# A change to a kernel

A Trainium2 kernel in Tile for eight cores. Each change is traced through the code before it is run; then its result is given, and at the end why.

## The inputs

From the reference program:

~~~python
kernel_name = 'mk_adj_preln_d2_adj_r2_b9e55c'
~~~

The reference program's inputs, by name, type and shape, before any split over the cores:

~~~text
x: bfloat16 [5120, 64]
adj: bfloat16 [5120, 5120]
L0_gnn_W_u: bfloat16 [64, 64]
L0_gnn_diag_u: bfloat16 [2048]
L0_gnn_par_u: bfloat16 [2]
L0_gnn_W_i: bfloat16 [64, 64]
L0_gnn_diag_i: bfloat16 [3072]
L0_gnn_par_i: bfloat16 [2]
L0_gnn_ln_gamma: bfloat16 [64]
L0_gnn_ln_beta: bfloat16 [64]
L1_gnn_W: bfloat16 [64, 128]
~~~

## The kernel

This version passes the check below.

~~~python
import concourse.bass as bass
from concourse import mybir
from concourse.masks import make_identity
BF = mybir.dt.bfloat16
F32 = mybir.dt.float32
ALU = mybir.AluOpType
ACTF = mybir.ActivationFunctionType
AX = mybir.AxisListType
GROUPS = [list(range(8))]
P = 128
NT = 40
EPS = 1e-5
def input_shard_spec():
    mesh = ("core_a", "core_b", "hbm")
    return {"adj": (None, mesh), "x": (mesh, None)}
def kernel(tc, ins, outs):
    nc = tc.nc
    adj, x, out = ins["adj"], ins["x"], outs[0]
    PE = mybir.EngineType.PE
    with (
        tc.sbuf_pool(name="sb", bufs=1) as sb,
        tc.sbuf_pool(name="wk", bufs=3) as wk,
        tc.psum_pool(name="ps", bufs=1) as ps,
    ):
        def bank(i, shape, dt, name):
            return ps.tile(shape, dt, offset=i * 2048, name=name)
        xo = sb.tile([P, 5, 64], BF, name="xo")
        nc.sync.dma_start(out=xo[:], in_=x.rearrange("(k p) f -> p k f", p=P))
        nat = sb.tile([P, NT, 640], BF, name="nat")
        src = adj.rearrange("(j p) n -> p j n", p=P)
        edges = [0, 1, 2, 4, 8, 12, 16, 20, 24, 28, 32, 36, 38, 40]
        for a, b in zip(edges, edges[1:]):
            nc.sync.dma_start(out=nat[:, a:b], in_=src[:, a:b])
        dg = sb.tile([NT, P], BF, name="dg")
        nc.scalar.dma_start(out=dg[0:16], in_=ins["L0_gnn_diag_u"].rearrange("(j p) -> j p", p=P))
        nc.scalar.dma_start(out=dg[16:40], in_=ins["L0_gnn_diag_i"].rearrange("(j p) -> j p", p=P))
        wui = sb.tile([P, 64], BF, name="wui")
        nc.scalar.dma_start(out=wui[0:64], in_=ins["L0_gnn_W_u"][:, :])
        nc.scalar.dma_start(out=wui[64:128], in_=ins["L0_gnn_W_i"][:, :])
        par = sb.tile([P, 2], BF, name="par")
        nc.scalar.dma_start(out=par[0:64], in_=ins["L0_gnn_par_u"][:].partition_broadcast(64))
        nc.scalar.dma_start(out=par[64:128], in_=ins["L0_gnn_par_i"][:].partition_broadcast(64))
        w1 = sb.tile([64, P], BF, name="w1")
        nc.scalar.dma_start(out=w1[:], in_=ins["L1_gnn_W"][:, :])
        gam = sb.tile([P, 64], BF, name="gam")
        nc.scalar.dma_start(out=gam[:], in_=ins["L0_gnn_ln_gamma"][:].partition_broadcast(P))
        bet = sb.tile([P, 64], BF, name="bet")
        nc.scalar.dma_start(out=bet[:], in_=ins["L0_gnn_ln_beta"][:].partition_broadcast(P))
        idb = sb.tile([P, P], BF, name="idb")
        make_identity(nc, idb[:])
        epst = sb.tile([P, 1], F32, name="epst")
        nc.vector.memset(epst[:], EPS)
        adjT = sb.tile([P, NT, 5, P], BF, name="adjT")
        eall = sb.tile([P, 8, 5, 64], BF, name="eall")
        rcv1 = [sb.tile([P, 8, 65], BF, name=f"rcv1_{b}") for b in range(5)]
        rcv2 = [sb.tile([P, 8, 64], BF, name=f"rcv2_{b}") for b in range(5)]
        fin = [sb.tile([P, 8, 64], BF, name=f"fin_{b}") for b in range(5)]
        pid = nc.vector.partition_id()
        with tc.manual_schedule(engines={PE}):
            setup = bank(1, [P, 1024], BF, "setup")
            nc.tensor.transpose(setup[:, 0:NT], dg[:], idb[0:NT, 0:NT])
            nc.tensor.transpose(setup[0:64, 64:128], w1[:, 0:64], idb[0:64, 0:64])
            nc.tensor.transpose(setup[0:64, 128:192], w1[:, 64:128], idb[0:64, 0:64])
            mu = sb.tile([P, 2, NT], F32, name="mu")
            nc.vector.memset(mu[:], 0.0)
            nc.vector.tensor_copy(mu[:, 0, 0:16], setup[:, 0:16])
            nc.vector.tensor_copy(mu[:, 1, 16:40], setup[:, 16:40])
            muo = sb.tile([P, 2, 5], F32, name="muo")
            nc.vector.tensor_copy(muo[:], mu[:, :, bass.ds(pid * 5, 5)])
            w1t = sb.tile([P, P], BF, name="w1t")
            nc.vector.memset(w1t[:], 0.0)
            nc.vector.tensor_copy(w1t[0:64, :], setup[0:64, 64:192])
            pp = sb.tile([P, 1], F32, name="pp")
            nc.vector.tensor_mul(pp[:], par[:, 0:1], par[:, 1:2])
            wf = sb.tile([P, 64], F32, name="wf")
            wsum = sb.tile([P, 1], F32, name="wsum")
            nc.vector.tensor_scalar(wf[:], wui[:], pp[:], None, ALU.mult)
            nc.vector.reduce_sum(wsum[:], wf[:], AX.X)
            nc.vector.tensor_scalar(wsum[:], wsum[:], 1.0 / 64, None, ALU.mult)
            wc = sb.tile([P, 64], BF, name="wc")
            nc.vector.tensor_scalar(wc[:], wf[:], wsum[:], None, ALU.subtract)
            def bc(ap):
                return ap.unsqueeze(2).to_broadcast([P, 5, 64])
            s0 = sb.tile([P, 5], F32, name="s0")
            nc.vector.reduce_sum(s0[:], xo[:], AX.X)
            nc.vector.tensor_scalar(s0[:], s0[:], 1.0 / 64, None, ALU.mult)
            xm = sb.tile([P, 5, 64], F32, name="xm")
            nc.vector.tensor_sub(xm[:], xo[:], bc(s0[:]))
            sq = sb.tile([P, 5, 64], F32, name="sq")
            nc.scalar.activation(sq[:], xm[:], ACTF.Square)
            v0 = sb.tile([P, 5], F32, name="v0")
            nc.vector.reduce_sum(v0[:], sq[:], AX.X)
            nc.scalar.activation(v0[:], v0[:], ACTF.Sqrt, bias=epst[:], scale=1.0 / 64)
            r0 = sb.tile([P, 5], F32, name="r0")
            nc.vector.reciprocal(r0[:], v0[:])
            ego = sb.tile([P, 5, 64], F32, name="ego")
            nc.vector.scalar_tensor_tensor(ego[:], xm[:], 0.0, bc(r0[:]), ALU.max, ALU.mult)
            hd = sb.tile([P, 5, 2, 64], BF, name="hd")
            for t in range(2):
                nc.vector.tensor_mul(hd[:, :, t, :], ego[:], bc(muo[:, t, :]))
            em0 = sb.tile([P, 5], F32, name="em0")
            nc.vector.reduce_sum(em0[:], ego[:], AX.X)
            nc.vector.tensor_scalar(em0[:], em0[:], 1.0 / 64, None, ALU.mult)
            egoc = sb.tile([P, 5, 64], F32, name="egoc")
            nc.vector.tensor_sub(egoc[:], ego[:], bc(em0[:]))
            base = sb.tile([P, 5, 64], F32, name="base")
            nc.gpsimd.tensor_add(base[:], ego[:], xo[:])
            nc.gpsimd.tensor_add(base[:], base[:], bet[:].unsqueeze(1).to_broadcast([P, 5, 64]))
            ta = bank(6, [P, 5, 64], F32, "ta")
            def trans(j):
                pt = bank(2 + j % 4, [P, 5, P], BF, f"pt{j}")
                for k in range(5):
                    nc.tensor.transpose(pt[:, k, :], nat[:, j, k * P:(k + 1) * P], idb[:])
                if j % 5 in (1, 3):
                    nc.scalar.copy(adjT[:, j], pt[:])
                else:
                    nc.vector.tensor_copy(adjT[:, j], pt[:])
            def stage_a(j):
                for k in range(5):
                    nc.tensor.matmul(
                        ta[:, k, :], lhsT=nat[:, j, k * P:(k + 1) * P], rhs=eall[:, j // 5, j % 5, :],
                        start=(j == 0 and k == 0), stop=(j == NT - 1), skip_group_check=True)
            for j in range(8):
                trans(j)
            eT = bank(7, [P, 5, P], BF, "eT")
            for k in range(5):
                nc.tensor.transpose(eT[:, k, :], hd[:, k].rearrange("p t f -> p (t f)"), idb[:])
            eTs = sb.tile([P, 5, P], BF, name="eTs")
            nc.vector.tensor_copy(eTs[:], eT[:])
            em = bank(0, [P, 5, 64], F32, "em")
            for k in range(5):
                nc.tensor.matmul(em[:, k, :], lhsT=eTs[:, k, :], rhs=wc[:], start=(k == 0), stop=True,
                                 skip_group_check=True)
            eo = sb.tile([P, 5, 64], BF, name="eo")
            nc.vector.tensor_add(eo[:], em[:], egoc[:])
            with tc.collective(replica_groups=GROUPS, shared_outs=[eall[:]], sems=1) as cc:
                inc = cc.remote_dma_broadcast_einops(
                    eall[:], eo[:], remote_sem=cc.sems[0], repeat="R p k f -> S p R k f")
                cc.wait_inc(cc.sems[0], inc, acquire=[eall[:]])
            na = 0
            for j in range(8, NT):
                trans(j)
                if j >= 16:
                    for _ in range(2):
                        if na < j:
                            stage_a(na)
                            na += 1
            while na < NT:
                stage_a(na)
                na += 1
            tb = sb.tile([P, 5, 65], BF, name="tb")
            nc.vector.memset(tb[:, :, 64:65], 1.0)
            nc.vector.tensor_copy(tb[:, :, 0:64], ta[:])
            x2 = sb.tile([P, 5, 64], F32, name="x2")
            y0 = sb.tile([P, 5, 64], F32, name="y0")
            rdeg = sb.tile([P, 5], F32, name="rdeg")
            u = sb.tile([P, 5, P], BF, name="u")
            nc.gpsimd.memset(u[:], 0.0)
            g = sb.tile([P, 5, 64], BF, name="g")
            y = sb.tile([P, 5, 64], BF, name="y")
            def stage_b(b):
                hs = sb.tile([P, 8, 65], BF, name=f"hs{b}")
                for half in range(2):
                    hp = bank(4 + 2 * (b % 2) + half, [P, 4, 65], F32, f"hp{b}_{half}")
                    for q in range(4):
                        j = 5 * (4 * half + q) + b
                        for k in range(5):
                            nc.tensor.matmul(hp[:, q, :], lhsT=adjT[:, j, k, :], rhs=tb[:, k, :],
                                             start=(q == 0 and k == 0), stop=(k == 4), skip_group_check=True)
                    if half:
                        nc.scalar.copy(hs[:, 4:8, :], hp[:])
                    else:
                        nc.vector.tensor_copy(hs[:, 0:4, :], hp[:])
                return hs
            def chunk_reduce(b):
                cb = bank(b % 3, [P, 512], F32, f"cb{b}")
                for s in range(8):
                    nc.tensor.matmul(cb[:, 0:65], lhsT=idb[:], rhs=rcv1[b][:, s, :], start=(s == 0), stop=(s == 7))
                return cb
            def chunk_ln(b, cb):
                st = wk.tile([P, 8], F32, name="st")
                junk = wk.tile([P, 64], F32, name="junk")
                nc.scalar.activation(junk[:], cb[:, 0:64], ACTF.Square, accum_out=st[:, 0:1])
                nc.scalar.activation(st[:, 1:2], st[:, 0:1], ACTF.Sqrt, bias=epst[:], scale=1.0 / 64)
                nc.vector.reciprocal(st[:, 2:3], st[:, 1:2])
                z = wk.tile([P, 64], F32, name="z")
                nc.vector.scalar_tensor_tensor(z[:], cb[:, 0:64], st[:, 2:3], gam[:], ALU.mult, ALU.mult)
                nc.vector.scalar_tensor_tensor(x2[:, b], z[:], 1.0, base[:, b], ALU.mult, ALU.add,
                                               accum_out=st[:, 3:4])
                nc.vector.tensor_scalar(st[:, 4:5], st[:, 3:4], -1.0 / 64, None, ALU.mult)
                nc.vector.tensor_scalar(u[:, b, 0:64], x2[:, b], st[:, 4:5], 0.0, ALU.add, ALU.max)
                junk2 = wk.tile([P, 64], F32, name="junk2")
                nc.scalar.activation(junk2[:], x2[:, b], ACTF.Square, bias=st[:, 4:5], accum_out=st[:, 5:6])
                nc.scalar.activation(st[:, 6:7], st[:, 5:6], ACTF.Sqrt, bias=epst[:], scale=1.0 / 64)
                nc.vector.reciprocal(st[:, 7:8], st[:, 6:7])
                nc.vector.tensor_scalar(rdeg[:, b:b + 1], cb[:, 64:65], 1.0, None, ALU.add)
                nc.vector.reciprocal(rdeg[:, b:b + 1], rdeg[:, b:b + 1])
                return st
            def chunk_t(b, cb):
                uT = cb[:, 256:320].bitcast(BF)
                nc.tensor.transpose(uT, u[:, b], idb[:])
                us = wk.tile([P, P], BF, name="us")
                nc.vector.tensor_copy(us[:], uT)
                return us
            def chunk_g(b, cb, us, st):
                nc.tensor.matmul(cb[:, 128:256], lhsT=us[:], rhs=w1t[:], start=True, stop=True)
                nc.scalar.activation(g[:, b], cb[:, 192:256], ACTF.Copy, scale=st[:, 7:8])
                nc.vector.scalar_tensor_tensor(y0[:, b], cb[:, 128:192], st[:, 7:8], x2[:, b], ALU.mult, ALU.add)
            acc = {}
            def stage_c(b, ks):
                if b not in acc:
                    acc[b] = bank(3 + b, [P, 8, 64], F32, f"acc{b}")
                for s in range(8):
                    j = 5 * s + b
                    for k in ks:
                        nc.tensor.matmul(acc[b][:, s, :], lhsT=adjT[:, j, k, :], rhs=g[:, k, :],
                                         start=(s == 0 and k == 0), stop=(k == 4), skip_group_check=True)
            with tc.collective(replica_groups=GROUPS, shared_outs=[r[:] for r in rcv1], sems=5) as cc:
                for b in range(5):
                    hs = stage_b(b)
                    inc = cc.remote_dma_broadcast_einops(
                        rcv1[b][:], hs[:], remote_sem=cc.sems[b], rearrange="R p S f -> S p R f")
                    cc.wait_inc(cc.sems[b], inc, acquire=[rcv1[b][:]])
            cbs, sts = {}, {}
            def chunk_all(b):
                cb = chunk_reduce(b)
                st = chunk_ln(b, cb)
                us = chunk_t(b, cb)
                chunk_g(b, cb, us, st)
            for b in range(4):
                chunk_all(b)
            for k in range(2):
                for b in range(5):
                    stage_c(b, [k])
            chunk_all(4)
            with tc.collective(replica_groups=GROUPS, shared_outs=[r[:] for r in rcv2], sems=5) as cc:
                for b in range(5):
                    stage_c(b, [2, 3, 4])
                    ns = sb.tile([P, 8, 64], BF, name=f"ns{b}")
                    nc.vector.tensor_copy(ns[:, 0:4], acc[b][:, 0:4])
                    nc.scalar.copy(ns[:, 4:8], acc[b][:, 4:8])
                    inc = cc.remote_dma_broadcast_einops(
                        rcv2[b][:], ns[:], remote_sem=cc.sems[b], rearrange="R p S f -> S p R f")
                    cc.wait_inc(cc.sems[b], inc, acquire=[rcv2[b][:]])
            with tc.collective(replica_groups=GROUPS, shared_outs=[r[:] for r in fin], sems=5) as cc:
                for b in range(5):
                    nr = bank(b % 3, [P, 64], F32, f"nr{b}")
                    for s in range(8):
                        nc.tensor.matmul(nr[:], lhsT=idb[:], rhs=rcv2[b][:, s, :], start=(s == 0), stop=(s == 7))
                    nc.vector.scalar_tensor_tensor(y[:, b], nr[:], rdeg[:, b:b + 1], y0[:, b], ALU.mult, ALU.add)
                    inc = cc.remote_dma_broadcast_einops(
                        fin[b][:], y[:, b], remote_sem=cc.sems[b], repeat="R p f -> S p R f")
                    cc.wait_inc(cc.sems[b], inc, acquire=[fin[b][:]])
            ov = out.rearrange("(r k p) f -> k p r f", k=5, p=P)
            for b in range(5):
                nc.sync.dma_start(out=ov[b], in_=fin[b][:])
~~~

## The check

Each version is built for the chip and then run in the instruction-level simulator with its race detector on. The run must end, and the outputs must be finite and agree with the reference within bounds. A version can fail by a data race, a semaphore race, a deadlock, NaN or inf, wrong values, a read of memory that it has not written, or a refusal by the build. The simulator fills memory that was never written with NaN and refuses most reads of bytes that still belong to an earlier tile. Tile gives a tile its slot at its first write; tiles of one tag take their slots in the order in which the code first writes them, while other ready work may be reordered; a deadlock over slots is found when the kernel is built.

## Change 1, to the kernel above

~~~diff
--- before.py
+++ after.py
@@ -10,13 +10,56 @@
 P = 128
 NT = 40
 EPS = 1e-5
+LAT = {("PE", "PE"): 0.0, ("DVE", "DVE"): 0.13, ("ACT", "ACT"): 0.05}
+class Plan:
+    def __init__(self):
+        self.ops = []
+    def op(self, engs, deps, fn, prio=0.0, ready=0.0, banks=None, frees=None):
+        o = dict(engs=engs, deps=[d for d in deps if d is not None], fn=fn, prio=prio, ready=ready,
+                 banks=banks, frees=frees, i=len(self.ops))
+        self.ops.append(o)
+        return o
+    def run(self, banks):
+        free = {"PE": 0.0, "DVE": 0.0, "ACT": 0.0}
+        pool = {b: 0.0 for b in banks}
+        left = list(self.ops)
+        while left:
+            best = None
+            for o in left:
+                if any("end" not in d for d in o["deps"]):
+                    continue
+                if o["banks"] and not pool:
+                    continue
+                for eng, dur in o["engs"]:
+                    t = max([o["ready"]] + [d["end"] + LAT.get((d["eng"], eng), 0.18 if eng != "NET" else 0.0)
+                                            for d in o["deps"]])
+                    if o["banks"]:
+                        t = max(t, min(pool.values()))
+                    t = max(t, free.get(eng, 0.0))
+                    flex = dur if len(o["engs"]) > 1 else 0.0
+                    key = (t + flex * 0.5, o["prio"], o["i"])
+                    if best is None or key < best[0]:
+                        best = (key, o, eng, t, dur)
+            _, o, eng, t, dur = best
+            o["eng"], o["start"], o["end"] = eng, t, t + dur
+            if eng in free:
+                free[eng] = t + dur
+            if o["banks"]:
+                b = min(pool, key=pool.get)
+                del pool[b]
+                o["bank"] = b
+            if o["frees"]:
+                pool[o["frees"]["bank"]] = t + dur + 0.18
+            left.remove(o)
+        for o in sorted(self.ops, key=lambda o: o["start"]):
+            o["fn"](o)
 def input_shard_spec():
     mesh = ("core_a", "core_b", "hbm")
     return {"adj": (None, mesh), "x": (mesh, None)}
 def kernel(tc, ins, outs):
     nc = tc.nc
     adj, x, out = ins["adj"], ins["x"], outs[0]
-    PE = mybir.EngineType.PE
+    ET = mybir.EngineType
     with (
         tc.sbuf_pool(name="sb", bufs=1) as sb,
         tc.sbuf_pool(name="wk", bufs=3) as wk,
@@ -24,233 +67,323 @@
     ):
         def bank(i, shape, dt, name):
             return ps.tile(shape, dt, offset=i * 2048, name=name)
+        pl = Plan()
+        V, S, T_ = nc.vector, nc.scalar, nc.tensor
+        dep = mybir.DependencyInfo(mybir.DependencyClass.Sync, mybir.DependencyReason.DATA)
         xo = sb.tile([P, 5, 64], BF, name="xo")
-        nc.sync.dma_start(out=xo[:], in_=x.rearrange("(k p) f -> p k f", p=P))
-        nat = sb.tile([P, NT, 640], BF, name="nat")
-        src = adj.rearrange("(j p) n -> p j n", p=P)
-        edges = [0, 1, 2, 4, 8, 12, 16, 20, 24, 28, 32, 36, 38, 40]
-        for a, b in zip(edges, edges[1:]):
-            nc.sync.dma_start(out=nat[:, a:b], in_=src[:, a:b])
-        dg = sb.tile([NT, P], BF, name="dg")
-        nc.scalar.dma_start(out=dg[0:16], in_=ins["L0_gnn_diag_u"].rearrange("(j p) -> j p", p=P))
-        nc.scalar.dma_start(out=dg[16:40], in_=ins["L0_gnn_diag_i"].rearrange("(j p) -> j p", p=P))
+        nc.sync.dma_start(out=xo[:], in_=x.rearrange("(p k) f -> p k f", p=P))
+        nat = sb.tile([P, 8, 5, 640], BF, name="nat")
+        src = adj.rearrange("(s p k) n -> p s k n", s=8, p=P)
+        def load(j):
+            return nc.sync.dma_start(out=nat[:, j // 5, j % 5], in_=src[:, j // 5, j % 5])
+        NE = 14
+        for j in range(NE):
+            load(j)
+        par = sb.tile([P, 2], BF, name="par")
         wui = sb.tile([P, 64], BF, name="wui")
-        nc.scalar.dma_start(out=wui[0:64], in_=ins["L0_gnn_W_u"][:, :])
-        nc.scalar.dma_start(out=wui[64:128], in_=ins["L0_gnn_W_i"][:, :])
-        par = sb.tile([P, 2], BF, name="par")
-        nc.scalar.dma_start(out=par[0:64], in_=ins["L0_gnn_par_u"][:].partition_broadcast(64))
-        nc.scalar.dma_start(out=par[64:128], in_=ins["L0_gnn_par_i"][:].partition_broadcast(64))
-        w1 = sb.tile([64, P], BF, name="w1")
-        nc.scalar.dma_start(out=w1[:], in_=ins["L1_gnn_W"][:, :])
-        gam = sb.tile([P, 64], BF, name="gam")
-        nc.scalar.dma_start(out=gam[:], in_=ins["L0_gnn_ln_gamma"][:].partition_broadcast(P))
-        bet = sb.tile([P, 64], BF, name="bet")
-        nc.scalar.dma_start(out=bet[:], in_=ins["L0_gnn_ln_beta"][:].partition_broadcast(P))
+        S.dma_start(out=par[0:64], in_=ins["L0_gnn_par_u"][:].partition_broadcast(64))
+        S.dma_start(out=par[64:128], in_=ins["L0_gnn_par_i"][:].partition_broadcast(64))
+        S.dma_start(out=wui[0:64], in_=ins["L0_gnn_W_u"][:, :])
+        S.dma_start(out=wui[64:128], in_=ins["L0_gnn_W_i"][:, :])
+        S.preload_act_table(ACTF.Sqrt)
+        dg = sb.tile([8, 640], BF, name="dg")
+        du, di = ins["L0_gnn_diag_u"], ins["L0_gnn_diag_i"]
+        nc.gpsimd.dma_start(out=dg[0:3, :], in_=du[0:1920].rearrange("(j p) -> j p", j=3))
+        nc.gpsimd.dma_start(out=dg[3:4, 0:128], in_=du[1920:2048].rearrange("(j p) -> j p", j=1))
+        nc.gpsimd.dma_start(out=dg[3:4, 128:640], in_=di[0:512].rearrange("(j p) -> j p", j=1))
+        nc.gpsimd.dma_start(out=dg[4:8, :], in_=di[512:3072].rearrange("(j p) -> j p", j=4))
         idb = sb.tile([P, P], BF, name="idb")
         make_identity(nc, idb[:])
+        mask = sb.tile([P, 2, 5, 8], F32, name="mask")
+        nc.gpsimd.memset(mask[:], 1.0)
+        nc.gpsimd.affine_select(out=mask[:, 0], in_=mask[:, 0], compare_op=ALU.is_gt, fill=0.0, base=2048,
+                                pattern=[[-1, 5], [-640, 8]], channel_multiplier=-5)
+        nc.gpsimd.affine_select(out=mask[:, 1], in_=mask[:, 1], compare_op=ALU.is_ge, fill=0.0, base=-2048,
+                                pattern=[[1, 5], [640, 8]], channel_multiplier=5)
+        w1 = sb.tile([64, P], BF, name="w1")
+        nc.gpsimd.dma_start(out=w1[:], in_=ins["L1_gnn_W"][:, :])
+        gam = sb.tile([P, 64], BF, name="gam")
+        nc.gpsimd.dma_start(out=gam[:], in_=ins["L0_gnn_ln_gamma"][:].partition_broadcast(P))
+        bet = sb.tile([P, 64], BF, name="bet")
+        nc.gpsimd.dma_start(out=bet[:], in_=ins["L0_gnn_ln_beta"][:].partition_broadcast(P))
+        w1t = sb.tile([P, P], BF, name="w1t")
+        nc.gpsimd.memset(w1t[:], 0.0)
+        tb = sb.tile([P, 5, 65], BF, name="tb")
+        nc.gpsimd.memset(tb[:, :, 64:65], 1.0)
+        u = sb.tile([P, 5, P], BF, name="u")
+        nc.gpsimd.memset(u[:], 0.0)
         epst = sb.tile([P, 1], F32, name="epst")
-        nc.vector.memset(epst[:], EPS)
+        V.memset(epst[:], EPS)
         adjT = sb.tile([P, NT, 5, P], BF, name="adjT")
         eall = sb.tile([P, 8, 5, 64], BF, name="eall")
         rcv1 = [sb.tile([P, 8, 65], BF, name=f"rcv1_{b}") for b in range(5)]
         rcv2 = [sb.tile([P, 8, 64], BF, name=f"rcv2_{b}") for b in range(5)]
         fin = [sb.tile([P, 8, 64], BF, name=f"fin_{b}") for b in range(5)]
-        pid = nc.vector.partition_id()
-        with tc.manual_schedule(engines={PE}):
-            setup = bank(1, [P, 1024], BF, "setup")
-            nc.tensor.transpose(setup[:, 0:NT], dg[:], idb[0:NT, 0:NT])
-            nc.tensor.transpose(setup[0:64, 64:128], w1[:, 0:64], idb[0:64, 0:64])
-            nc.tensor.transpose(setup[0:64, 128:192], w1[:, 64:128], idb[0:64, 0:64])
-            mu = sb.tile([P, 2, NT], F32, name="mu")
-            nc.vector.memset(mu[:], 0.0)
-            nc.vector.tensor_copy(mu[:, 0, 0:16], setup[:, 0:16])
-            nc.vector.tensor_copy(mu[:, 1, 16:40], setup[:, 16:40])
-            muo = sb.tile([P, 2, 5], F32, name="muo")
-            nc.vector.tensor_copy(muo[:], mu[:, :, bass.ds(pid * 5, 5)])
-            w1t = sb.tile([P, P], BF, name="w1t")
-            nc.vector.memset(w1t[:], 0.0)
-            nc.vector.tensor_copy(w1t[0:64, :], setup[0:64, 64:192])
-            pp = sb.tile([P, 1], F32, name="pp")
-            nc.vector.tensor_mul(pp[:], par[:, 0:1], par[:, 1:2])
-            wf = sb.tile([P, 64], F32, name="wf")
-            wsum = sb.tile([P, 1], F32, name="wsum")
-            nc.vector.tensor_scalar(wf[:], wui[:], pp[:], None, ALU.mult)
-            nc.vector.reduce_sum(wsum[:], wf[:], AX.X)
-            nc.vector.tensor_scalar(wsum[:], wsum[:], 1.0 / 64, None, ALU.mult)
-            wc = sb.tile([P, 64], BF, name="wc")
-            nc.vector.tensor_scalar(wc[:], wf[:], wsum[:], None, ALU.subtract)
+        pid = V.partition_id()
+        bufs = [eall, *rcv1, *rcv2, *fin]
+        with (
+            tc.manual_schedule(engines={ET.PE, ET.DVE, ET.Activation}),
+            tc.collective(replica_groups=GROUPS, shared_outs=[t[:] for t in bufs], sems=16) as cc,
+        ):
+            def send(dst, srct, sem, **kw):
+                inc = cc.remote_dma_broadcast_einops(dst, srct, remote_sem=cc.sems[sem], **kw)
+                cc.wait_inc(cc.sems[sem], inc, acquire=[dst])
+            def dve(dur, deps, fn, **kw):
+                return pl.op([("DVE", dur)], deps, lambda o: fn(), **kw)
+            def act(dur, deps, fn, **kw):
+                return pl.op([("ACT", dur)], deps, lambda o: fn(), **kw)
+            def pe(dur, deps, fn, **kw):
+                return pl.op([("PE", dur)], deps, lambda o: fn(), **kw)
+            def net(dur, deps, fn, **kw):
+                return pl.op([("NET", dur)], deps, lambda o: fn(), **kw)
             def bc(ap):
                 return ap.unsqueeze(2).to_broadcast([P, 5, 64])
-            s0 = sb.tile([P, 5], F32, name="s0")
-            nc.vector.reduce_sum(s0[:], xo[:], AX.X)
-            nc.vector.tensor_scalar(s0[:], s0[:], 1.0 / 64, None, ALU.mult)
+            pp = sb.tile([P, 1], F32, name="pp")
+            wf = sb.tile([P, 64], F32, name="wf")
+            wsum = sb.tile([P, 2], F32, name="wsum")
+            wc = sb.tile([P, 64], BF, name="wc")
+            w_1 = act(0.2, [], lambda: S.activation(pp[:], par[:, 0:1], ACTF.Copy, scale=par[:, 1:2]), ready=3.6)
+            w_2 = act(0.3, [w_1], lambda: S.activation(wf[:], wui[:], ACTF.Copy, scale=pp[:],
+                                                       accum_out=wsum[:, 0:1]), ready=4.2)
+            w_3 = act(0.2, [w_2], lambda: S.mul(wsum[:, 1:2], wsum[:, 0:1], -1.0 / 64))
+            w_4 = act(0.2, [w_3], lambda: S.activation(wc[:], wf[:], ACTF.Identity, bias=wsum[:, 1:2]))
+            setup = bank(0, [P, 1024], BF, "setup")
+            mu = sb.tile([P, 2, 5, 8], F32, name="mu")
+            muo = sb.tile([P, 2, 5], F32, name="muo")
+            dgT = setup[:, 0:40].rearrange("p (k r) -> p k r", k=5)
+            def f_dg():
+                for k in range(5):
+                    T_.transpose(dgT[:, k, :], dg[:].rearrange("r (p k) -> r k p", k=5)[:, k, :], idb[0:8, 0:8])
+            d_1 = pe(0.3, [], f_dg, ready=4.0)
+            d_2 = dve(0.15, [d_1], lambda: V.tensor_mul(
+                mu[:], mask[:], dgT.unsqueeze(1).to_broadcast([P, 2, 5, 8])))
+            d_3 = dve(0.1, [d_2], lambda: V.tensor_copy(muo[:], mu[:, :, :, bass.ds(pid, 1)].rearrange(
+                "p t k o -> p t (k o)")))
+            bs = sb.tile([P, 5, 6], F32, name="bs")
+            mv = sb.tile([P, 5, 2], F32, name="mv")
+            sd = sb.tile([P, 5], F32, name="sd")
+            r0 = sb.tile([P, 5], F32, name="r0")
             xm = sb.tile([P, 5, 64], F32, name="xm")
-            nc.vector.tensor_sub(xm[:], xo[:], bc(s0[:]))
-            sq = sb.tile([P, 5, 64], F32, name="sq")
-            nc.scalar.activation(sq[:], xm[:], ACTF.Square)
-            v0 = sb.tile([P, 5], F32, name="v0")
-            nc.vector.reduce_sum(v0[:], sq[:], AX.X)
-            nc.scalar.activation(v0[:], v0[:], ACTF.Sqrt, bias=epst[:], scale=1.0 / 64)
-            r0 = sb.tile([P, 5], F32, name="r0")
-            nc.vector.reciprocal(r0[:], v0[:])
+            rm = sb.tile([P, 2, 5], F32, name="rm")
+            hd = sb.tile([P, 5, 2, 64], BF, name="hd")
             ego = sb.tile([P, 5, 64], F32, name="ego")
-            nc.vector.scalar_tensor_tensor(ego[:], xm[:], 0.0, bc(r0[:]), ALU.max, ALU.mult)
-            hd = sb.tile([P, 5, 2, 64], BF, name="hd")
-            for t in range(2):
-                nc.vector.tensor_mul(hd[:, :, t, :], ego[:], bc(muo[:, t, :]))
             em0 = sb.tile([P, 5], F32, name="em0")
-            nc.vector.reduce_sum(em0[:], ego[:], AX.X)
-            nc.vector.tensor_scalar(em0[:], em0[:], 1.0 / 64, None, ALU.mult)
             egoc = sb.tile([P, 5, 64], F32, name="egoc")
-            nc.vector.tensor_sub(egoc[:], ego[:], bc(em0[:]))
+            def f_bs():
+                for k in range(5):
+                    V.bn_stats(bs[:, k, :], xo[:, k, :])
+            def f_ba():
+                for k in range(5):
+                    V.bn_aggr(mv[:, k, :], bs[:, k, :])
+            def f_hd():
+                V.scalar_tensor_tensor(
+                    hd[:].rearrange("p k t f -> p t k f"), xm[:].unsqueeze(1).to_broadcast([P, 2, 5, 64]), 0.0,
+                    rm[:].unsqueeze(3).to_broadcast([P, 2, 5, 64]), ALU.max, ALU.mult)
+            l_1 = dve(0.65, [], f_bs, ready=2.3, prio=-9)
+            l_2 = dve(0.4, [l_1], f_ba, prio=-9)
+            l_3 = act(0.2, [l_2], lambda: S.activation(sd[:], mv[:, :, 1], ACTF.Sqrt, bias=epst[:]), prio=-9)
+            l_4 = dve(0.4, [l_2], lambda: V.tensor_sub(xm[:], xo[:], bc(mv[:, :, 0])), prio=-9)
+            l_5 = dve(0.1, [l_3], lambda: V.reciprocal(r0[:], sd[:]), prio=-9)
+            l_6 = dve(0.1, [l_5, d_3], lambda: V.tensor_mul(
+                rm[:], muo[:], r0[:].unsqueeze(1).to_broadcast([P, 2, 5])), prio=-9)
+            l_7 = dve(0.75, [l_6, l_4], f_hd, prio=-9)
+            l_8 = dve(0.4, [l_5, l_4], lambda: V.scalar_tensor_tensor(
+                ego[:], xm[:], 0.0, bc(r0[:]), ALU.max, ALU.mult), prio=-5)
+            l_9 = dve(0.4, [l_8], lambda: V.reduce_sum(em0[:], ego[:], AX.X), prio=-5)
+            l_10 = dve(0.4, [l_9], lambda: V.scalar_tensor_tensor(
+                egoc[:], bc(em0[:]), -1.0 / 64, ego[:], ALU.mult, ALU.add), prio=-5)
+            eT = bank(7, [P, 5, P], BF, "eT")
+            eTs = sb.tile([P, 5, P], BF, name="eTs")
+            eo = sb.tile([P, 5, 64], BF, name="eo")
+            em = bank(0, [P, 5, 64], F32, "em")
+            def f_eT():
+                for k in range(5):
+                    T_.transpose(eT[:, k, :], hd[:, k].rearrange("p t f -> p (t f)"), idb[:])
+            def f_em():
+                for k in range(5):
+                    T_.matmul(em[:, k, :], lhsT=eTs[:, k, :], rhs=wc[:], start=(k == 0), stop=True,
+                              skip_group_check=True)
+            st_eo = {}
+            def f_eo():
+                st_eo["i"] = V.tensor_add(eo[:], em[:], egoc[:])
+            def f_eg():
+                send(eall[:], eo[:], 15, repeat="R p k f -> S p R k f")
+                for j in range(NE, NT):
+                    ld = load(j)
+                    if j == NE:
+                        tc.add_manual_dep(ld.ins, st_eo["i"].ins.name, dep,
+                                          reason="the gather takes the DMA engines first")
+            e_1 = pe(0.3, [l_7], f_eT, prio=-9)
+            e_2 = [dve(0.25, [e_1], lambda: V.tensor_copy(eTs[:, 0:3], eT[:, 0:3]), prio=-9),
+                   act(0.27, [e_1], lambda: S.copy(eTs[:, 3:5], eT[:, 3:5]), prio=-9)]
+            e_3 = pe(0.2, [*e_2, w_4, d_2], f_em, prio=-9)
+            e_4 = dve(0.4, [e_3, l_10], f_eo, prio=-9)
+            e_5 = net(2.75, [e_4], f_eg)
+            ta = bank(6, [P, 5, 64], F32, "ta")
+            def arrive(j):
+                return 2.75 + 0.497 * j + (1.9 if j >= NE else 0.0)
+            ptile = {}
+            def f_t(o, j):
+                pt = ptile[j] = bank(o["bank"], [P, 5, P], BF, f"pt{j}")
+                for k in range(5):
+                    T_.transpose(pt[:, k, :], nat[:, j // 5, j % 5, k * P:(k + 1) * P], idb[:])
+            def f_tc(o, j):
+                if o["eng"] == "DVE":
+                    V.tensor_copy(adjT[:, j], ptile[j][:])
+                else:
+                    S.copy(adjT[:, j], ptile[j][:])
+            na = [0]
+            def f_a(j):
+                for k in range(5):
+                    T_.matmul(ta[:, k, :], lhsT=nat[:, j // 5, j % 5, k * P:(k + 1) * P], rhs=eall[:, j // 5, j % 5, :],
+                              start=(na[0] == 0 and k == 0), stop=(na[0] == NT - 1), skip_group_check=True)
+                na[0] += 1
+            evac, a_ops = {}, []
+            for j in range(NT):
+                t_op = pl.op([("PE", 0.31)], [], lambda o, j=j: f_t(o, j), ready=arrive(j), banks=True,
+                             prio=50 + (10 if j % 5 == 4 else 0))
+                evac[j] = pl.op([("DVE", 0.4), ("ACT", 0.58)], [t_op], lambda o, j=j: f_tc(o, j), prio=10, frees=t_op)
+                a_ops.append(pe(0.16, [e_5], lambda j=j: f_a(j), ready=arrive(j), prio=20))
             base = sb.tile([P, 5, 64], F32, name="base")
-            nc.gpsimd.tensor_add(base[:], ego[:], xo[:])
-            nc.gpsimd.tensor_add(base[:], base[:], bet[:].unsqueeze(1).to_broadcast([P, 5, 64]))
-            ta = bank(6, [P, 5, 64], F32, "ta")
-            def trans(j):
-                pt = bank(2 + j % 4, [P, 5, P], BF, f"pt{j}")
-                for k in range(5):
-                    nc.tensor.transpose(pt[:, k, :], nat[:, j, k * P:(k + 1) * P], idb[:])
-                if j % 5 in (1, 3):
-                    nc.scalar.copy(adjT[:, j], pt[:])
-                else:
-                    nc.vector.tensor_copy(adjT[:, j], pt[:])
-            def stage_a(j):
-                for k in range(5):
-                    nc.tensor.matmul(
-                        ta[:, k, :], lhsT=nat[:, j, k * P:(k + 1) * P], rhs=eall[:, j // 5, j % 5, :],
-                        start=(j == 0 and k == 0), stop=(j == NT - 1), skip_group_check=True)
-            for j in range(8):
-                trans(j)
-            eT = bank(7, [P, 5, P], BF, "eT")
-            for k in range(5):
-                nc.tensor.transpose(eT[:, k, :], hd[:, k].rearrange("p t f -> p (t f)"), idb[:])
-            eTs = sb.tile([P, 5, P], BF, name="eTs")
-            nc.vector.tensor_copy(eTs[:], eT[:])
-            em = bank(0, [P, 5, 64], F32, "em")
-            for k in range(5):
-                nc.tensor.matmul(em[:, k, :], lhsT=eTs[:, k, :], rhs=wc[:], start=(k == 0), stop=True,
-                                 skip_group_check=True)
-            eo = sb.tile([P, 5, 64], BF, name="eo")
-            nc.vector.tensor_add(eo[:], em[:], egoc[:])
-            with tc.collective(replica_groups=GROUPS, shared_outs=[eall[:]], sems=1) as cc:
-                inc = cc.remote_dma_broadcast_einops(
-                    eall[:], eo[:], remote_sem=cc.sems[0], repeat="R p k f -> S p R k f")
-                cc.wait_inc(cc.sems[0], inc, acquire=[eall[:]])
-            na = 0
-            for j in range(8, NT):
-                trans(j)
-                if j >= 16:
-                    for _ in range(2):
-                        if na < j:
-                            stage_a(na)
-                            na += 1
-            while na < NT:
-                stage_a(na)
-                na += 1
-            tb = sb.tile([P, 5, 65], BF, name="tb")
-            nc.vector.memset(tb[:, :, 64:65], 1.0)
-            nc.vector.tensor_copy(tb[:, :, 0:64], ta[:])
+            def f_base():
+                nc.gpsimd.tensor_add(base[:], ego[:], xo[:])
+                nc.gpsimd.tensor_add(base[:], base[:], bet[:].unsqueeze(1).to_broadcast([P, 5, 64]))
+            def f_w1():
+                T_.transpose(eT[0:64, 0, 0:64], w1[:, 0:64], idb[0:64, 0:64])
+                T_.transpose(eT[0:64, 0, 64:128], w1[:, 64:128], idb[0:64, 0:64])
+            net(0.0, [l_8, e_5], f_base)
+            q_1 = pe(0.1, [e_5], f_w1, prio=15)
+            q_2 = act(0.2, [q_1], lambda: S.copy(w1t[0:64, :], eT[0:64, 0, :]), prio=12)
+            t_1 = [dve(0.26, a_ops, lambda: V.tensor_copy(tb[:, 0:3, 0:64], ta[:, 0:3]), prio=-5),
+                   act(0.16, a_ops, lambda: S.copy(tb[:, 3:5, 0:64], ta[:, 3:5]), prio=-5)]
             x2 = sb.tile([P, 5, 64], F32, name="x2")
             y0 = sb.tile([P, 5, 64], F32, name="y0")
             rdeg = sb.tile([P, 5], F32, name="rdeg")
-            u = sb.tile([P, 5, P], BF, name="u")
-            nc.gpsimd.memset(u[:], 0.0)
             g = sb.tile([P, 5, 64], BF, name="g")
             y = sb.tile([P, 5, 64], BF, name="y")
-            def stage_b(b):
-                hs = sb.tile([P, 8, 65], BF, name=f"hs{b}")
-                for half in range(2):
-                    hp = bank(4 + 2 * (b % 2) + half, [P, 4, 65], F32, f"hp{b}_{half}")
-                    for q in range(4):
-                        j = 5 * (4 * half + q) + b
-                        for k in range(5):
-                            nc.tensor.matmul(hp[:, q, :], lhsT=adjT[:, j, k, :], rhs=tb[:, k, :],
-                                             start=(q == 0 and k == 0), stop=(k == 4), skip_group_check=True)
-                    if half:
-                        nc.scalar.copy(hs[:, 4:8, :], hp[:])
-                    else:
-                        nc.vector.tensor_copy(hs[:, 0:4, :], hp[:])
-                return hs
-            def chunk_reduce(b):
-                cb = bank(b % 3, [P, 512], F32, f"cb{b}")
+            hps, hss = {}, {}
+            def f_b(b, s):
+                half, q = divmod(s, 4)
+                if q == 0:
+                    hps[b, half] = bank((7, 6, 4, 5)[(2 * b + half) % 4], [P, 4, 65], F32, f"hp{b}_{half}")
+                for k in range(5):
+                    T_.matmul(hps[b, half][:, q, :], lhsT=adjT[:, 5 * s + b, k, :], rhs=tb[:, k, :],
+                              start=(q == 0 and k == 0), stop=(k == 4), skip_group_check=True)
+            def f_hs(b, half):
+                if half == 0:
+                    hss[b] = sb.tile([P, 8, 65], BF, name=f"hs{b}")
+                    V.tensor_copy(hss[b][:, 0:4, :], hps[b, 0][:])
+                else:
+                    S.copy(hss[b][:, 4:8, :], hps[b, 1][:])
+            def f_bsend(b):
+                send(rcv1[b][:], hss[b][:], b, rearrange="R p S f -> S p R f")
+            bn, b_units, b_evac = {}, [], {}
+            for b in range(5):
+                units = []
                 for s in range(8):
-                    nc.tensor.matmul(cb[:, 0:65], lhsT=idb[:], rhs=rcv1[b][:, s, :], start=(s == 0), stop=(s == 7))
-                return cb
-            def chunk_ln(b, cb):
-                st = wk.tile([P, 8], F32, name="st")
+                    d = [*t_1, evac[5 * s + b]]
+                    if b >= 2:
+                        d.append(b_evac[b - 2, s // 4])
+                    units.append(pe(0.165, d, lambda b=b, s=s: f_b(b, s), prio=100 + b))
+                b_evac[b, 0] = dve(0.34, units[0:4], lambda b=b: f_hs(b, 0), prio=-4)
+                b_evac[b, 1] = act(0.27, units[4:8], lambda b=b: f_hs(b, 1), prio=-4)
+                bn[b] = net(1.7, [b_evac[b, 0], b_evac[b, 1]], lambda b=b: f_bsend(b))
+                b_units += units
+            cbs, sts, uss, zs = {}, {}, {}, {}
+            def f_r(b):
+                cb = cbs[b] = bank(b % 3, [P, 512], F32, f"cb{b}")
+                sts[b] = sb.tile([P, 24], F32, name=f"st{b}")
+                zs[b] = sb.tile([P, 64], F32, name=f"z{b}")
+                uss[b] = sb.tile([P, P], BF, name=f"us{b}")
+                for s in range(8):
+                    T_.matmul(cb[:, 0:65], lhsT=idb[:], rhs=rcv1[b][:, s, :], start=(s == 0), stop=(s == 7))
+            def f_sq(b):
                 junk = wk.tile([P, 64], F32, name="junk")
-                nc.scalar.activation(junk[:], cb[:, 0:64], ACTF.Square, accum_out=st[:, 0:1])
-                nc.scalar.activation(st[:, 1:2], st[:, 0:1], ACTF.Sqrt, bias=epst[:], scale=1.0 / 64)
-                nc.vector.reciprocal(st[:, 2:3], st[:, 1:2])
-                z = wk.tile([P, 64], F32, name="z")
-                nc.vector.scalar_tensor_tensor(z[:], cb[:, 0:64], st[:, 2:3], gam[:], ALU.mult, ALU.mult)
-                nc.vector.scalar_tensor_tensor(x2[:, b], z[:], 1.0, base[:, b], ALU.mult, ALU.add,
-                                               accum_out=st[:, 3:4])
-                nc.vector.tensor_scalar(st[:, 4:5], st[:, 3:4], -1.0 / 64, None, ALU.mult)
-                nc.vector.tensor_scalar(u[:, b, 0:64], x2[:, b], st[:, 4:5], 0.0, ALU.add, ALU.max)
-                junk2 = wk.tile([P, 64], F32, name="junk2")
-                nc.scalar.activation(junk2[:], x2[:, b], ACTF.Square, bias=st[:, 4:5], accum_out=st[:, 5:6])
-                nc.scalar.activation(st[:, 6:7], st[:, 5:6], ACTF.Sqrt, bias=epst[:], scale=1.0 / 64)
-                nc.vector.reciprocal(st[:, 7:8], st[:, 6:7])
-                nc.vector.tensor_scalar(rdeg[:, b:b + 1], cb[:, 64:65], 1.0, None, ALU.add)
-                nc.vector.reciprocal(rdeg[:, b:b + 1], rdeg[:, b:b + 1])
-                return st
-            def chunk_t(b, cb):
-                uT = cb[:, 256:320].bitcast(BF)
-                nc.tensor.transpose(uT, u[:, b], idb[:])
-                us = wk.tile([P, P], BF, name="us")
-                nc.vector.tensor_copy(us[:], uT)
-                return us
-            def chunk_g(b, cb, us, st):
-                nc.tensor.matmul(cb[:, 128:256], lhsT=us[:], rhs=w1t[:], start=True, stop=True)
-                nc.scalar.activation(g[:, b], cb[:, 192:256], ACTF.Copy, scale=st[:, 7:8])
-                nc.vector.scalar_tensor_tensor(y0[:, b], cb[:, 128:192], st[:, 7:8], x2[:, b], ALU.mult, ALU.add)
-            acc = {}
-            def stage_c(b, ks):
+                S.activation(junk[:], cbs[b][:, 0:64], ACTF.Square, accum_out=sts[b][:, 0:1])
+            def f_sd(b):
+                S.activation(sts[b][:, 1:2], sts[b][:, 0:1], ACTF.Sqrt, bias=epst[:], scale=1.0 / 64)
+            def f_z(b):
+                V.scalar_tensor_tensor(zs[b][:], cbs[b][:, 0:64], sts[b][:, 2:3], gam[:], ALU.mult, ALU.mult)
+            def f_x2(b):
+                V.tensor_add(x2[:, b], zs[b][:], base[:, b])
+            def f_sd2(b):
+                S.activation(sts[b][:, 12:13], sts[b][:, 11:12], ACTF.Sqrt, bias=epst[:])
+            def f_u(b):
+                V.tensor_scalar(u[:, b, 0:64], x2[:, b], sts[b][:, 10:11], 0.0, ALU.subtract, ALU.max)
+            def f_uT(b):
+                T_.transpose(cbs[b][:, 256:320].bitcast(BF), u[:, b], idb[:])
+            def f_us(b):
+                V.tensor_copy(uss[b][:], cbs[b][:, 256:320].bitcast(BF))
+            def f_g(b):
+                T_.matmul(cbs[b][:, 128:256], lhsT=uss[b][:], rhs=w1t[:], start=True, stop=True)
+            def f_gs(b):
+                V.tensor_scalar(g[:, b], cbs[b][:, 192:256], sts[b][:, 13:14], None, ALU.mult)
+            def f_y0(b):
+                V.scalar_tensor_tensor(y0[:, b], cbs[b][:, 128:192], sts[b][:, 13:14], x2[:, b], ALU.mult, ALU.add)
+            def f_rd(b):
+                V.tensor_scalar(sts[b][:, 14:15], cbs[b][:, 64:65], 1.0, None, ALU.add)
+                V.reciprocal(rdeg[:, b:b + 1], sts[b][:, 14:15])
+            gs, done = {}, {}
+            for b in range(5):
+                r = pe(0.27, [bn[b], *done.get(b - 3, [])], lambda b=b: f_r(b), prio=10 + b)
+                a1 = act(0.2, [r], lambda b=b: f_sq(b), prio=b)
+                a2 = act(0.2, [a1], lambda b=b: f_sd(b), prio=b)
+                a3 = dve(0.07, [a2], lambda b=b: V.reciprocal(sts[b][:, 2:3], sts[b][:, 1:2]), prio=b)
+                a4 = dve(0.2, [a3], lambda b=b: f_z(b), prio=b)
+                a5 = dve(0.14, [a4], lambda b=b: f_x2(b), prio=b)
+                a6 = dve(0.13, [a5], lambda b=b: V.bn_stats(sts[b][:, 4:10], x2[:, b]), prio=b)
+                a7 = dve(0.07, [a6], lambda b=b: V.bn_aggr(sts[b][:, 10:12], sts[b][:, 4:10]), prio=b)
+                a8 = act(0.2, [a7], lambda b=b: f_sd2(b), prio=b)
+                a9 = dve(0.16, [a7], lambda b=b: f_u(b), prio=b)
+                a10 = pe(0.07, [a9], lambda b=b: f_uT(b), prio=b)
+                a11 = dve(0.13, [a10], lambda b=b: f_us(b), prio=b)
+                a12 = dve(0.07, [a8], lambda b=b: V.reciprocal(sts[b][:, 13:14], sts[b][:, 12:13]), prio=b)
+                a13 = pe(0.07, [a11, q_2], lambda b=b: f_g(b), prio=b)
+                gs[b] = dve(0.13, [a13, a12], lambda b=b: f_gs(b), prio=b)
+                a15 = dve(0.2, [a13, a12], lambda b=b: f_y0(b), prio=30 + b)
+                a16 = dve(0.27, [r], lambda b=b: f_rd(b), prio=40 + b)
+                done[b] = [gs[b], a15, a16]
+            acc, nss = {}, {}
+            def f_c(b, k, s):
                 if b not in acc:
                     acc[b] = bank(3 + b, [P, 8, 64], F32, f"acc{b}")
+                T_.matmul(acc[b][:, s, :], lhsT=adjT[:, 5 * s + b, k, :], rhs=g[:, k, :],
+                          start=(s == 0 and k == 0), stop=(k == 4), skip_group_check=True)
+            def f_ns(b, half):
+                if half == 0:
+                    V.tensor_copy(nss[b][:, 0:4], acc[b][:, 0:4])
+                else:
+                    S.copy(nss[b][:, 4:8], acc[b][:, 4:8])
+            def f_csend(b):
+                send(rcv2[b][:], nss[b][:], 5 + b, rearrange="R p S f -> S p R f")
+            order = [(b, k) for k in range(3) for b in range(5)] + [(0, 3), (1, 3), (2, 3), (0, 4), (1, 4), (2, 4)]
+            order += [(3, 3), (3, 4), (4, 3), (4, 4)]
+            c_units = {b: [] for b in range(5)}
+            for n, (b, k) in enumerate(order):
+                prev = c_units[b][-8:]
                 for s in range(8):
-                    j = 5 * s + b
-                    for k in ks:
-                        nc.tensor.matmul(acc[b][:, s, :], lhsT=adjT[:, j, k, :], rhs=g[:, k, :],
-                                         start=(s == 0 and k == 0), stop=(k == 4), skip_group_check=True)
-            with tc.collective(replica_groups=GROUPS, shared_outs=[r[:] for r in rcv1], sems=5) as cc:
-                for b in range(5):
-                    hs = stage_b(b)
-                    inc = cc.remote_dma_broadcast_einops(
-                        rcv1[b][:], hs[:], remote_sem=cc.sems[b], rearrange="R p S f -> S p R f")
-                    cc.wait_inc(cc.sems[b], inc, acquire=[rcv1[b][:]])
-            cbs, sts = {}, {}
-            def chunk_all(b):
-                cb = chunk_reduce(b)
-                st = chunk_ln(b, cb)
-                us = chunk_t(b, cb)
-                chunk_g(b, cb, us, st)
-            for b in range(4):
-                chunk_all(b)
-            for k in range(2):
-                for b in range(5):
-                    stage_c(b, [k])
-            chunk_all(4)
-            with tc.collective(replica_groups=GROUPS, shared_outs=[r[:] for r in rcv2], sems=5) as cc:
-                for b in range(5):
-                    stage_c(b, [2, 3, 4])
-                    ns = sb.tile([P, 8, 64], BF, name=f"ns{b}")
-                    nc.vector.tensor_copy(ns[:, 0:4], acc[b][:, 0:4])
-                    nc.scalar.copy(ns[:, 4:8], acc[b][:, 4:8])
-                    inc = cc.remote_dma_broadcast_einops(
-                        rcv2[b][:], ns[:], remote_sem=cc.sems[b], rearrange="R p S f -> S p R f")
-                    cc.wait_inc(cc.sems[b], inc, acquire=[rcv2[b][:]])
-            with tc.collective(replica_groups=GROUPS, shared_outs=[r[:] for r in fin], sems=5) as cc:
-                for b in range(5):
-                    nr = bank(b % 3, [P, 64], F32, f"nr{b}")
-                    for s in range(8):
-                        nc.tensor.matmul(nr[:], lhsT=idb[:], rhs=rcv2[b][:, s, :], start=(s == 0), stop=(s == 7))
-                    nc.vector.scalar_tensor_tensor(y[:, b], nr[:], rdeg[:, b:b + 1], y0[:, b], ALU.mult, ALU.add)
-                    inc = cc.remote_dma_broadcast_einops(
-                        fin[b][:], y[:, b], remote_sem=cc.sems[b], repeat="R p f -> S p R f")
-                    cc.wait_inc(cc.sems[b], inc, acquire=[fin[b][:]])
-            ov = out.rearrange("(r k p) f -> k p r f", k=5, p=P)
+                    d = [gs[k], *([prev[s]] if k else [*b_units, *b_evac.values()])]
+                    c_units[b].append(pe(0.033, d, lambda b=b, k=k, s=s: f_c(b, k, s), prio=200 + n))
+            ov = out.rearrange("(r p k) f -> k p r f", r=8, p=P)
             for b in range(5):
+                nss[b] = sb.tile([P, 8, 64], BF, name=f"ns{b}")
+            nrs = {}
+            def f_nr(b):
+                nrs[b] = bank(b % 3, [P, 64], F32, f"nr{b}")
+                for s in range(8):
+                    T_.matmul(nrs[b][:], lhsT=idb[:], rhs=rcv2[b][:, s, :], start=(s == 0), stop=(s == 7))
+            def f_y(b):
+                V.scalar_tensor_tensor(y[:, b], nrs[b][:], rdeg[:, b:b + 1], y0[:, b], ALU.mult, ALU.add)
+            def f_out(b):
+                send(fin[b][:], y[:, b], 10 + b, repeat="R p f -> S p R f")
                 nc.sync.dma_start(out=ov[b], in_=fin[b][:])
+            ys = {}
+            for b in range(5):
+                e1 = dve(0.34, c_units[b], lambda b=b: f_ns(b, 0), prio=-3)
+                e2 = act(0.27, c_units[b], lambda b=b: f_ns(b, 1), prio=-3)
+                n1 = net(1.7, [e1, e2], lambda b=b: f_csend(b))
+                n2 = pe(0.27, [n1, *done[b], *done[3 if b == 0 else 4 if b == 1 else 4], *ys.get(b - 3, [])],
+                        lambda b=b: f_nr(b), prio=10 + b)
+                ys[b] = [dve(0.2, [n2], lambda b=b: f_y(b), prio=-2)]
+                net(1.7, ys[b], lambda b=b: f_out(b))
+            pl.run([1, 2, 3, 4, 5])
~~~

### Trace

1. Hunks in order.
 (a) `LAT` and `Plan`: a build-time list scheduler; `run` calls each `fn` sorted by planned start.
 (b) x is loaded as `"(p k) f -> p k f"` and adj as `"(s p k) n -> p s k n"`. Loads 0..13 are issued early and 14..39 inside `f_eg`.
 (c) `dg` becomes [8,640], filled by four DMAs; `mask`, `w1t`, `tb` and `u` are filled on gpsimd.
 (d) Three engines are manually scheduled in one collective with 16 semaphores and all receive buffers.
 (e) The layer-0 setup uses bn_stats, a `mask` product, `muo` and `rm`; banks 0 and 7.
 (f) Transposes take banks 1..5 from the pool; `ta` is bank 6.
 (g) Stage b uses banks 7,6,4,5; `cb`/`nr` use 0..2; `acc` uses 3..7.
 (h) The output view becomes `"(r p k) f -> k p r f"`.

2. Is every byte of `dg` written? Rows 0..2 take u[0:1920]; row 3 takes 128 values of u and 512 of i; rows 4..7 take i[512:3072]. That is 1920+128+512+2560 = 5120 = 8·640. `dgT[p,k,r]` is node 640r+5p+k. The first mask keeps 2048-5p-k-640r > 0, the second keeps the complement. `ds(pid,1)` picks r = core. This closes, and it fixes the row convention: partition p, slot k means node 5p+k.

3. Semaphores. `eall` uses 15, `rcv1` 0..4, `rcv2` 5..9, `fin` 10..14. Each index has one send and one wait, and each receive buffer is separate and written once, so no increment of another send can meet a wait. Closed.

4. Could a late load be read before it is issued? `arrive(14)` = 2.75+6.958+1.9 = 11.6. The chain to `e_4`: bn_stats 2.3–2.95, aggregate to about 3.5, `d_3` near 5.0, `l_6` near 5.25, `l_7` near 6.1, `e_1` 6.6, `e_2` 7.05, `e_3` 7.4, `e_4` about 8, perhaps 9 with contention from evacuations. `f_eg` runs at the end of `e_4`, before 11.6, so the loads precede the transposes in trace order.

5. Banks shared by pool and fixed users. Could `hp` for b=1 (banks 4,5) be written while a transpose there is not copied out? The last arrival is 2.75+0.497·39+1.9 = 24.03. The last stage-a unit runs to about 24.2, the last transpose and its copy end later. PE costs 0.31+0.16 = 0.47 per tile against 0.497 arrival. Stage b, with priorities of 100 and up, likely starts behind the pending transposes (50 and 60) and b=1 about 1.3 later, after all copies. `cb1` in bank 1 comes after a further send. Bank 0: `em` waits on `d_2`; bank 7: `q_2` reads `eT` soon after the gather; bank 6: `t_1` has read `ta`. `acc` waits for all `b_units` and `b_evac`. `nr0` waits on `done[0]` and `done[3]`, `nr1` on `done[4]`, `nr2` on `done[2]` and `done[4]`. No cycle appears.

6. Accumulation flags. The Trainium skill's PSUM page says a starting matmul clears the bits of its whole bank over the written quadrants, and later matmuls overwrite where the bit is clear. `f_a` starts only with `na[0] == 0 and k == 0`; `f_c` starts at `s == 0 and k == 0`, and the eight units of one (b,0) have equal dependencies and are ordered by `i`. `f_b` starts at q=0, whose tile (j=b or 20+b) is copied long before. `cb` reuses one bank with later starts, but only after the earlier group ends, and cleared bits leave data. Closed.

7. Operands. `f_hd` has three free dims; `d_2` has one PSUM input; gpsimd touches only SBUF; `uT` writes 128 two-byte elements on a 4-byte boundary. `u`'s upper half and `tb[:, :, 64:65]` come from gpsimd memsets issued before use. `nat` stays 40·640·2 = 51200 bytes per partition, so space does not grow materially.

8. Does stage a survive the row permutation? lhsT is `nat[:, s, kk, k*P:(k+1)*P]`, rhs `eall[:, s, kk]`: both have row 640s+5p+kk on partition p. The output `ta[m,k]` belongs to local column 128k+m. Stage b contracts `adjT[m, j, k, p]`, also column 128k+m, with `tb[m,k]`. Rows and the intermediate agree. The row emitted is 640s+5p+b, which matches `base[:, b]` and `x`.

9. Does stage c agree as well? `f_c` uses `lhsT=adjT[:, 5 * s + b, k, :]`, `rhs=g[:, k, :]`. The column of partition m is 128k+m, since the transpose reads `k * P:(k + 1) * P` and the adj load leaves n in natural order. `g[m,k]` descends from `rcv1[k]`, hence local node 5m+k. For k=0, m=1: adj column 1 is multiplied by g of node 5. For k=1, m=0: column 128 meets node 1. For k=4, m=127 both are 639. In the former layout `"(k p) f -> p k f"` made g[m,k] node 128k+m, which matched. Nothing between permutes g: `f_u`, `f_uT`, `f_g` and `f_gs` keep partition and slot.

10. Size of that error. `rdeg` still comes from the true row sums, and `y0` is right, so only the neighbour mean is computed with misassigned weights. Results stay finite. If adj is sparse or varies strongly, the difference is large; if it is dense with near-equal entries over 5120 columns, a permuted mean moves little and the bounds might absorb it. The distribution in `setup_float32` and the bounds are not printed.

11. Weighing: setup, semaphores, banks, flags and late loads close. The remaining fault is certain on every schedule: stage c pairs column 128k+m with node 5m+k. The forecast is finite but wrong outputs, with the doubt lying in how much the neighbour term weighs beside `y0`.

Verdict before the run: it gives wrong values (chance of passing: 32 in 100).

### Result

The version was refused by the build.

~~~text
AssertionError: scalar_tensor_tensor: out lowers to [[640, 128], [64, 2], [128, 5], [1, 64]], which has 3 free dimensions of more than one element; the compiler back end takes at most two besides the partition dimension (contiguous dimensions merge: slice or rearrange the operand so that they do, or issue one scalar_tensor_tensor per outer index) (the compiler back end: "ScalarTensorTensor instruction requires 2D or 3D inputs")
~~~

## Trying a fix

The message is about `out` of `scalar_tensor_tensor`: steps and counts [64, 2], [128, 5], [1, 64] behind the partitions. Only `f_hd`, added by the change, has that shape. In `hd` a row is 640 elements, `k` steps 128 and `t` steps 64; the view `"p k t f -> p t k f"` puts `t` outside `k`, so nothing merges and three dimensions remain where two are allowed. One instruction per `t` leaves [128, 5], [1, 64] and keeps the fused product with `rm`. The other calls of this instruction have at most two free dimensions. Step 9 names a second fault, hidden by the refusal: column 128k+m meets `g` of node 5m+k. Reading `nat` columns with step 5 in `f_t` and `f_a` cures it and keeps the new row layout.

~~~diff
--- before.py
+++ after.py
@@ -177,7 +177,6 @@
                     V.bn_aggr(mv[:, k, :], bs[:, k, :])
             def f_hd():
-                V.scalar_tensor_tensor(
-                    hd[:].rearrange("p k t f -> p t k f"), xm[:].unsqueeze(1).to_broadcast([P, 2, 5, 64]), 0.0,
-                    rm[:].unsqueeze(3).to_broadcast([P, 2, 5, 64]), ALU.max, ALU.mult)
+                for t in range(2):
+                    V.scalar_tensor_tensor(hd[:, :, t, :], xm[:], 0.0, bc(rm[:, t, :]), ALU.max, ALU.mult)
             l_1 = dve(0.65, [], f_bs, ready=2.3, prio=-9)
             l_2 = dve(0.4, [l_1], f_ba, prio=-9)
@@ -227,5 +226,5 @@
                 pt = ptile[j] = bank(o["bank"], [P, 5, P], BF, f"pt{j}")
                 for k in range(5):
-                    T_.transpose(pt[:, k, :], nat[:, j // 5, j % 5, k * P:(k + 1) * P], idb[:])
+                    T_.transpose(pt[:, k, :], nat[:, j // 5, j % 5].rearrange("p (m k) -> p k m", k=5)[:, k, :], idb[:])
             def f_tc(o, j):
                 if o["eng"] == "DVE":
@@ -236,5 +235,6 @@
             def f_a(j):
                 for k in range(5):
-                    T_.matmul(ta[:, k, :], lhsT=nat[:, j // 5, j % 5, k * P:(k + 1) * P], rhs=eall[:, j // 5, j % 5, :],
+                    T_.matmul(ta[:, k, :], lhsT=nat[:, j // 5, j % 5].rearrange("p (m k) -> p k m", k=5)[:, k, :],
+                              rhs=eall[:, j // 5, j % 5, :],
                               start=(na[0] == 0 and k == 0), stop=(na[0] == NT - 1), skip_group_check=True)
                 na[0] += 1
~~~

Both halves of `hd` are still written before `f_eT`, each with two free dimensions. With the strided view, `ta[m, k]` and `adjT` both stand for local column 5m+k, so stages a and b stay consistent and stage c now meets the right `g`. No space, semaphore or bank is added. The risks are a refusal of the strided stationary operand and a further fault in the never-run large schedule; a pass is more likely than not. Chance of passing: 70 in 100.

The patched version stopped with an error in the simulator.

~~~text
concourse.bass_interp.WorkerFailure: Worker process crashed during simulation: 1 (exit code 1), 2 (exit code 1), 3 (exit code 1), 5 (exit code 1), 6 (exit code 1), 7 (exit code 1), 8 (exit code 1)
Worker 1 raised AssertionError: InstActivation's scale access pattern must be float32, not bfloat16
(The other workers' errors are in this exception's `raised`, and on stderr.)
~~~

### A second try, on top of the first

The first fault is gone: the version builds, so the refusal of `f_hd` and the strided views no longer stand in the way, and a fault that the refusal hid shows. The simulator wants the `scale` access pattern of an activation in float32 and got bfloat16. The change put the product of the two parameters on ScalarE, as `S.activation(pp[:], par[:, 0:1], ACTF.Copy, scale=par[:, 1:2])`, and `par` is a `BF` tile. The kernel before formed it with `tensor_mul` on VectorE. The other tensor scales and biases are `pp`, `wsum` and `epst`, all `F32`. The repair has to keep bfloat16 out of `scale`; a VectorE product with `pp` as float32 output does so without an additional tile, and `w_2` still depends on `w_1`.

~~~diff
--- before.py
+++ after.py
@@ -143,5 +143,5 @@
             wsum = sb.tile([P, 2], F32, name="wsum")
             wc = sb.tile([P, 64], BF, name="wc")
-            w_1 = act(0.2, [], lambda: S.activation(pp[:], par[:, 0:1], ACTF.Copy, scale=par[:, 1:2]), ready=3.6)
+            w_1 = dve(0.1, [], lambda: V.tensor_mul(pp[:], par[:, 0:1], par[:, 1:2]), ready=3.6)
             w_2 = act(0.3, [w_1], lambda: S.activation(wf[:], wui[:], ACTF.Copy, scale=pp[:],
                                                        accum_out=wsum[:, 0:1]), ready=4.2)
~~~

No activation takes a bfloat16 scale any more, and `pp` holds the same product. The operation moves to VectorE in the plan, which may shift other entries slightly; the listed dependencies are unchanged. The simulator stopped early, so the later stages, with their collectives and bank reuse, have not been seen to run. The column pairing is mended already. A further hidden fault is the main risk. Chance of passing: 74 in 100.

The patched version passed the check.

The run confirms that the build accepts both `hd` calls and that a float32 `pp` satisfies the scale check; it was not run on a chip. The patches cure both reported faults. The single fused `hd` instruction is given up, and `w_1` moves from ScalarE to VectorE. The strided columns in `f_t` and `f_a` were never tested alone, so their need rests on the code. A float32 copy of `par` would be another place to mend the scale.

## Why change 1 failed

Two dimensions of more than one element merge only when the outer step equals the inner step times the inner count. For k over f, 64·1 is not 128; for t over k, 128·5 is not 64. The limit on what remains comes from the build's message. Before the change, two `tensor_mul` calls each wrote one `hd[:, :, t, :]`, with two free dimensions.

The second refusal has its own rule, from the simulator: a tensor given as an activation's scale is float32. Before the change `par` entered only a VectorE `tensor_mul`, and a VectorE operand may be read at its own dtype.

The column pairing is a rule of the contraction: the index on the partitions of `adjT` and that of `g` must name the same node. The old `x` layout, `"(k p) f -> p k f"`, gave column 128k+m on both sides. No run isolated this fault.

On a chip. The build refuses this version, so no program exists and nothing reaches a chip.

The trace in hindsight. Step 7 went wrong. It wrote "`f_hd` has three free dims" and moved on to `d_2` without testing that count against what a `scalar_tensor_tensor` accepts. It also passed over the dtype of the scale in `w_1`. Step 11 carried both on with its claim that the setup closes. Signs were in the code: every other `scalar_tensor_tensor` there has at most two free dimensions, and `pp` and `wsum`, the other tensors that ScalarE takes as scale or bias in the weight setup, are `F32`.

Steps 8 and 9 hold: by the code, stage c pairs column 128k+m with node 5m+k. The failing version never reached its values, so how far the outputs would have moved stays open. The patched version reads every fifth column in `f_t` and `f_a` and passed, but no run tested it without those two lines. The forecast ranked wrong values first, although a build refusal comes before any run.

To carry over. When a change gives a `scalar_tensor_tensor` a rearranged or broadcast view (here to fuse two `tensor_mul` calls), write out each operand's [step, count] pairs, merge what is contiguous, and compare the remaining free dimensions with the two that this instruction takes. Where an activation takes a tensor as `scale`, check that the tensor is float32. When a change permutes the rows of one operand, check in every later contraction that both operands still name the same node on each partition.
